# A change to a kernel

A Trainium2 kernel in raw Bass. Each change is traced through the code before it is run; then its result is given, and at the end why.

## The inputs

From the reference program:

~~~python
kernel_name = 'mk_decoder_preln_d2_seqx_r8_2e7b72'
~~~

The reference program's inputs, by name, type and shape:

~~~text
x: float32 [128, 64, 128]
ctx_1024: float32 [128, 64, 128]
mask_BxSxS2_ff0: float32 [128, 64, 64]
L0_attn_Wq: float32 [128, 1024]
L0_attn_Wkv: float32 [128, 128]
L0_attn_Wout: float32 [1024, 128]
L0_attn_bout: float32 [128]
L0_attn_rel_emb: float32 [32, 16]
L0_xattn_Wq: float32 [128, 128]
L0_xattn_bq: float32 [128]
L0_xattn_Wk: float32 [128, 128]
L0_xattn_bk: float32 [128]
L0_xattn_Wv: float32 [128, 128]
L0_xattn_bv: float32 [128]
L0_xattn_Wo: float32 [128, 128]
L0_xattn_bo: float32 [128]
L0_ffn_clip_x: float32 [1]
L0_ffn_clip_down: float32 [1]
L0_ffn_w_gate: float32 [352, 128]
L0_ffn_w_up: float32 [352, 128]
L0_ffn_w_down: float32 [128, 352]
L1_attn_norm1_w: float32 [128]
L1_attn_norm2_w: float32 [128]
L1_attn_g_wq: float32 [128, 128]
L1_attn_g_kv_down: float32 [128, 32]
L1_attn_g_k_up: float32 [32, 32]
L1_attn_g_v_up: float32 [32, 32]
L1_attn_g_wo: float32 [128, 128]
L1_attn_l_wq: float32 [128, 128]
L1_attn_l_wk: float32 [128, 32]
L1_attn_l_wv: float32 [128, 32]
L1_attn_l_wo: float32 [128, 128]
L1_xattn_Wq: float32 [128, 1024]
L1_xattn_bq: float32 [1024]
L1_xattn_Wk: float32 [128, 1024]
L1_xattn_bk: float32 [1024]
L1_xattn_Wv: float32 [128, 1024]
L1_xattn_bv: float32 [1024]
L1_xattn_Wo: float32 [1024, 128]
L1_xattn_bo: float32 [128]
L1_ffn_weight: float32 [128, 128]
L1_ffn_aux_weight1: float32 [128, 128]
L1_ffn_aux_weight2: float32 [128, 128]
L1_ffn_bias: float32 [128]
~~~

## The kernel

This version passes the check below. Parts that the changes do not touch are left out, as marked.

~~~python
from contextlib import ExitStack
import numpy as np
import concourse.bass as bass
from concourse import mybir
F32 = mybir.dt.float32
BF16 = mybir.dt.bfloat16
ALU = mybir.AluOpType
ACT = mybir.ActivationFunctionType
AX = mybir.AxisListType
P = 128
D = 128
S = 64
HEADS = 16
DH = 64
HD = 8
# ... lines 16 to 26 left out
CONSTS = {}
def constants():
    cols, at = [], 0
    def put(name, a):
        nonlocal at
        full = np.zeros((P, a.shape[1]), np.float32)
        full[:a.shape[0]] = a
        CONSTS[name] = (at, a.shape[0], a.shape[1])
        cols.append(full)
        at += a.shape[1]
    put("ident", np.eye(P, dtype=np.float32))
# ... lines 38 to 60 left out
def after(eng, sem, t, back=0, per=1):
    if isinstance(t, int) and t - back < 0:
        return
    eng.wait_ge(sem, (t - back + 1) * per)
def gate(k, eng):
    eng.sem_inc(k["gates"], 1)
def landed(eng, sems, t, s, back=0):
    if isinstance(t, int) and t - back < 0:
        return
    eng.wait_ge(sems[s], (t - s - back) * 8 + 16)
def skewed(eng, n, pieces, unroll=2, whole_blocks=False):
    deepest = max(lag for lag, _ in pieces)
    start = min(-(-(deepest + 4) // unroll) * unroll, n)
    def step(u, parity):
        for lag, piece in pieces:
            t = u - lag
            if not isinstance(t, int) or 0 <= t < n:
                piece(t, (parity - lag) % unroll)
    for u in range(start):
        step(u, u % unroll)
    if start < n:
        if whole_blocks:
            eng.addr_align(256, max_nops=0)
        with eng.Fori(start // unroll, n // unroll) as i:
            for m in range(unroll):
                step(i * unroll + m, m)
    for u in range(n, n + deepest):
        step(u, u % unroll)
def tile_of(tensor, t):
    return tensor[:, t * D:(t + 1) * D] if isinstance(t, int) else tensor[:, bass.ds(t * D, D)]
# ... lines 91 to 95 left out
def const(k, name):
    at, rows, width = CONSTS[name]
    return k["constant"][0:rows, at:at + width]
def allocator(nc, ctx, prefix):
    def sb(name, shape, dt=F32):
        return ctx.enter_context(nc.sbuf_tensor(f"{prefix}_{name}", shape, dt))
    def ps(name, dt=F32):
        return ctx.enter_context(nc.psum_tensor(f"{prefix}_{name}", [P, 2048 // (4 if dt == F32 else 2)], dt))
    def sem(name):
        handle = ctx.enter_context(nc.semaphore(f"{prefix}_{name}"))
        USED.add(handle.num)
        return handle
# ... lines 108 to 121 left out
    sb, _, _ = allocator(k["nc"], res, "late")
# ... lines 123 to 128 left out
def load_late_weights(k, sp, loaded):
    dr = k["dram"]
# ... lines 131 to 134 left out
    for to, frm in parts:
        sp.dma_start(to, frm, allow_slow_non_contiguous=True).then_inc(loaded, 16)
    sp.wait_ge(loaded, 16 * len(parts))
def setup(k, res, first):
    nc, dr = k["nc"], k["dram"]
    sb, _, _ = allocator(nc, res, "w")
    k["constant"] = sb("constant", [P, CW])
    k["X"] = sb("x", [P, k["NT"] * D])
    k["H"] = sb("h", [P, k["NT"] * D])
# ... lines 144 to 173 left out
    with ExitStack() as ctx:
        sb, ps, sem = allocator(nc, ctx, "prep")
# ... lines 176 to 200 left out
        ident = const(k, "ident")
        loads = []
        def load(dst, src):
            loads.append((dst, src))
        load(k["constant"][:, :], dr["constants"])
        load(rel[:, :], dr["L0_attn_rel_emb"])
        load(k["a_wq"][:, :], dr["L0_attn_Wq"])
        for c in range(2):
            load(k["a_wkk"][:, c, :], dr["L0_attn_Wkv"][:, 0:DH])
        load(k["a_wv"][:, :], dr["L0_attn_Wkv"][:, DH:2 * DH])
        load(k["a_wo"][:, :, :], dr["L0_attn_Wout"].rearrange("(c p) n -> p c n", p=P))
        load(xwo[:, :, :], dr["L1_xattn_Wo"].rearrange("(c p) n -> p c n", p=P))
        load(k["l_bias"][:, :], dr["L1_ffn_bias"].rearrange("(p a) -> p a", a=1))
        for n, name in enumerate(("L0_attn_bout", "L0_xattn_bo", "L1_xattn_bo")):
            load(rows[0:1, n, :], dr[name].rearrange("(a n) -> a n", a=1))
        for name, dst in (("L0_xattn_Wq", "cwq"), ("L0_xattn_Wk", "cwk"), ("L0_xattn_Wv", "cwv"),
                          ("L0_xattn_Wo", "cwo"), ("L1_ffn_weight", "lw"),
                          ("L1_ffn_aux_weight1", "la1"), ("L1_ffn_aux_weight2", "la2")):
            load(sq[dst][:, :], dr[name])
        for name, dst in (("L0_xattn_bq", k["c_bq"]), ("L0_xattn_bk", k["c_bk"])):
            load(dst[:, :], dr[name].rearrange("(p a) -> p a", a=1))
        load(cbv[:, :], dr["L0_xattn_bv"].rearrange("(p a) -> p a", a=1))
        for n, name in enumerate(("L0_ffn_clip_x", "L0_ffn_clip_down")):
            load(k["f_clip"][:, n:n + 1], dr[name].rearrange("(a n) -> a n", a=1).to_broadcast([P, 1]))
        for n, name in enumerate(("L0_ffn_w_gate", "L0_ffn_w_up")):
            for c, (f0, fn) in enumerate(FCH):
                load(fw[0:fn, 3 * n + c, 0:D], dr[name][f0:f0 + fn, :])
        load(fw[:, 6, :], dr["L0_ffn_w_down"])
        for n, name in enumerate(("L1_attn_norm1_w", "L1_attn_norm2_w")):
            load(nw[:, n:n + 1], dr[name].rearrange("(p a) -> p a", a=1))
        load(raw_s[0][:, 0:D], dr["L1_attn_g_wq"])
        load(kvd[:, :], dr["L1_attn_g_kv_down"])
        load(kvup[:, 0:32], dr["L1_attn_g_k_up"])
        load(kvup[:, 32:64], dr["L1_attn_g_v_up"])
        load(raw_s[1][:, 0:D], dr["L1_attn_l_wq"])
        load(raw_s[1][:, D:D + 32], dr["L1_attn_l_wk"])
        load(raw_s[1][:, D + 32:D + 64], dr["L1_attn_l_wv"])
        for n, name in enumerate(("L1_attn_g_wo", "L1_attn_l_wo")):
            for pair in range(2):
                for q in range(4):
                    load(k["s_wo"][n][pair * 64 + q * 16:pair * 64 + q * 16 + 16, :],
                         dr[name][pair * 64:pair * 64 + 64, :].rearrange("(g r d) c -> r g d c", g=2, d=HD)[q])
        load(xbv[:, :], dr["L1_xattn_bv"].rearrange("(c p) -> p c", p=P))
        with nc.Block() as block:
            @block.sync
            def _(sp):
                sp.dma_start(*loads[0]).then_inc(first_loaded, 16)
                for to, frm in loads[2::2]:
                    sp.dma_start(to, frm, allow_slow_non_contiguous=True).then_inc(loaded, 16)
                for c0 in range(0, k["NT"], 8):
                    n = min(8, k["NT"] - c0)
                    sp.dma_start(k["X"][:, c0 * D:(c0 + n) * D].rearrange("p (t d) -> p t d", d=D),
                                 dr["x"].rearrange("(t p) d -> p t d", p=P)[:, c0:c0 + n, :]).then_inc(x_loaded, 16)
                sp.wait_ge(loaded, 16 * (len(loads) - 2))
                sp.wait_ge(x_loaded, 16 * -(-k["NT"] // 8))
# ... lines 256 to 271 left out
            def _(pe):
# ... lines 273 to 282 left out
                for n, name in enumerate(("cwq", "cwk", "cwv", "cwo")):
                    pe.transpose(pa[:, n * D:(n + 1) * D], sq[name][:, :], ident)
                pe.transpose(pb[:, 0:D], sq["lw"][:, :], ident)
                pe.transpose(pb[0:32, D:2 * D], kvd[:, :], ident).then_inc(tposed, 1)
# ... lines 287 to 300 left out
                for n in range(6):
                    fn = FCH[n % 3][1]
                    bank = pf if n < 3 else pg
                    pe.transpose(bank[:, (n % 3) * D:(n % 3) * D + fn], fq[0:fn, n, 0:D], ident[0:fn, 0:fn])
                for c, (f0, fn) in enumerate(FCH):
                    pe.transpose(ph[0:fn, c * D:(c + 1) * D], fq[:, 6, f0:f0 + fn], ident)
                pe.matmul(ph[:, 3 * D:4 * D], k["ones"][:, :], fdiag[:, :], start=True, stop=True).then_inc(fT, 1)
            @block.vector
            def _(dve):
# ... lines 310 to 312 left out
                for e in range(2):
                    for n, bank in enumerate((pc, pd)):
                        src = bank[:, :].rearrange("p (j h e) -> p h j e", h=8, e=2)[:, :, :, e]
                        dve.scalar_tensor_tensor(out=k["a_bias"][:, e, :, n * 32:n * 32 + 32], in0=src, scalar=float(DH) ** 0.5,
# ... lines 317 to 354 left out
                dve.tensor_scalar(fdiag[:, :], ident, fscale[:, 6:7], None, ALU.mult).then_inc(fd, 1)
# ... lines 356 to 370 left out
def new_norm(nc, ctx, prefix):
    sb, ps, sem = allocator(nc, ctx, prefix + "n")
    return {"stats": sb("stats", [P, 2, 6]), "mv": sb("mv", [P, 2, 2]), "ve": sb("ve", [P, 2]), "rstd": sb("rstd", [P, 2]),
            "xn": sb("xn", [P, 2, D]), "xT": sb("xT", [P, 2, P]),
            "stats_done": sem("stats"), "mv_done": sem("mean_var"), "ve_done": sem("var_eps"), "rstd_done": sem("rstd"),
            "xn_done": sem("normed"), "xT_psum": sem("xT_psum"), "xT_done": sem("xT")}
def norm_measure(k, norm, dve, src, t, s):
    dve.bn_stats(norm["stats"][:, s, :], src).then_inc(norm["stats_done"], 1)
# ... lines 379 to 388 left out
def norm_apply(norm, dve, src, t, s):
    after(dve, norm["rstd_done"], t)
    after(dve, norm["xT_psum"], t, 2)
    dve.tensor_scalar(norm["xn"][:, s, :], src, norm["mv"][:, s, 0:1], norm["rstd"][:, s:s + 1],
                      ALU.subtract, ALU.mult).then_inc(norm["xn_done"], 1)
def wide_self_attention(k):
    nc, NT, X = k["nc"], k["NT"], k["X"]
    ident = const(k, "ident")
    scale = float(DH) ** -0.5
    with ExitStack() as ctx:
        sb, ps, sem = allocator(nc, ctx, "sa")
        norm = new_norm(nc, ctx, "sa")
# ... lines 401 to 410 left out
        misc = ps("misc")
# ... lines 412 to 415 left out
        q_psum, q_done, kv_psum, k_done, v_done = sem("q_psum"), sem("q"), sem("kv_psum"), sem("k"), sem("v")
# ... lines 417 to 420 left out
        with nc.Block() as block:
            @block.tensor
            def _(pe):
                def turn(t, four):
# ... lines 425 to 427 left out
                    after(pe, v_done, t, 1, per=3)
                    pe.transpose(misc[:, 0:P], norm["xn"][:, s, :], ident).then_inc(norm["xT_psum"], 1)
                def key_value(t, four):
                    s = four % 2
                    xT = norm["xT"]
                    after(pe, norm["xT_done"], t)
                    pe.matmul(misc[:, P:2 * P], k["a_wkk"][:, :, :].rearrange("p a b -> p (a b)"), xT[:, s, :], start=True, stop=True)
                    pe.matmul(misc[:, 2 * P:2 * P + DH], xT[:, s, :], k["a_wv"][:, :], start=True, stop=True).then_inc(kv_psum, 1)
                def queries(t, four):
                    s = four % 2
                    for b in range(2):
# ... lines 439 to 443 left out
                        last.then_inc(q_psum, 1)
                def scores(t, four):
# ... lines 446 to 449 left out
                    for ch in range(8):
                        for e in range(2):
                            for b in range(2):
                                r, i = slice(e * 64, e * 64 + 64), slice(b * 64, b * 64 + 64)
                                last = pe.matmul(qs[e][i, ch * S:(ch + 1) * S], qT[r, s, ch, i], kT[r, s, i], start=True, stop=True)
                    last.then_inc(s_psum, 1)
                def turn_probs(t, four):
                    s = four % 2
                    after(pe, prob_done, t)
                    for e in range(2):
                        after(pe, p_done, t, 1, per=2)
                        for m in range(4):
                            last = pe.transpose(pp[e][:, m * P:(m + 1) * P],
                                                sc[:, s, e, 2 * m:2 * m + 2, :].rearrange("p a b -> p (a b)"), ident)
                        last.then_inc(p_psum, 1)
                def attend(t, four):
                    s = four % 2
                    after(pe, v_done, t, per=3)
# ... lines 468 to 470 left out
                    for b in range(2):
                        for u in range(2):
                            for e in range(2):
                                r = slice(u * 64, u * 64 + 64)
# ... lines 475 to 484 left out
                skewed(pe, NT, [(2, scores), (1, turn), (4, attend), (1, key_value), (1, queries), (3, turn_probs), (4, output)], 4)
            @block.scalar
            def _(act):
                def turned(t, four):
                    s = four % 2
                    after(act, norm["xT_psum"], t)
                    after(act, q_psum, t, 2, per=2)
                    act.activation(norm["xT"][:, s, :], misc[:, 0:P], ACT.Copy).then_inc(norm["xT_done"], 1)
                def key_value(t, four):
# ... lines 494 to 496 left out
                    act.activation(kT[:, s, :], misc[:, P:2 * P], ACT.Copy).then_inc(k_done, 1)
                    after(act, o_psum, t, 4)
                    act.activation(vx[:, four, 0, :], misc[:, 2 * P:2 * P + DH], ACT.Copy).then_inc(v_done, 1)
                    for r in range(2):
                        act.activation(vx[r * 64:r * 64 + 64, four, 1, :], misc[64 - r * 64:128 - r * 64, 2 * P:2 * P + DH],
                                       ACT.Copy).then_inc(v_done, 1)
                def queries(t, four):
                    s = four % 2
                    after(act, s_psum, t, 2)
                    for b in range(2):
                        act.wait_ge(q_psum, t * 2 + b + 1)
                        act.activation(qT[:, s, 4 * b:4 * b + 4, :].rearrange("p c i -> p (c i)"), qs[b][:, :], ACT.Copy).then_inc(q_done, 1)
# ... lines 509 to 512 left out
                def probsT(t, four):
                    s = four % 2
                    after(act, o_psum, t, 2)
                    for e in range(2):
                        act.wait_ge(p_psum, t * 2 + e + 1)
                        act.activation(pt[:, s, e, :, :, :].rearrange("p m b i -> p (m b i)"), pp[e][:, :], ACT.Copy).then_inc(p_done, 1)
                def outT(t, four):
# ... lines 520 to 522 left out
                    for u in range(2):
                        act.activation(oT[:, s, u, :, :].rearrange("p m i -> p (m i)"), oo[u][:, :], ACT.Copy).then_inc(o_done, 1)
                skewed(act, NT, [(1, turned), (4, outT), (1, key_value), (1, queries), (2, exponent), (3, probsT)], 4)
            @block.vector
            def _(dve):
# ... lines 528 to 559 left out
                skewed(dve, NT, [(5, residual), (0, measure), (2, softmax), (0, apply), (4, copy_x), (2, sums)], 4)
            @block.gpsimd
            def _(pool):
                def rsqrt(t, four):
                    norm_rsqrt(k, norm, pool, t, four % 2)
                def normalise(t, four):
                    s = four % 2
                    after(pool, inv_done, t)
                    v = sc[:, s, :, :, :].rearrange("p e c j -> p (e c) j")
                    pool.tensor_tensor(v, v, bcast(rs[:, s, :], 2, S), ALU.mult).then_inc(prob_done, 1)
                skewed(pool, NT, [(0, rsqrt), (2, normalise)], 4)
def wide_cross_attention(k):
    nc, NT, X = k["nc"], k["NT"], k["X"]
    ident = const(k, "ident")
    scale = float(DH) ** -0.5
    with ExitStack() as ctx:
        sb, ps, sem = allocator(nc, ctx, "xa")
        norm = new_norm(nc, ctx, "xa")
        last = new_norm(nc, ctx, "la")
        th = sb("th", [P, 2, P])
# ... lines 580 to 586 stand in the diff
        vx = sb("vx", [P, 4, 2, 4, 2, DH])
        sc = sb("sc", [P, 2, 2, 8, S])
        mx = sb("mx", [P, 2, 16])
        sm = sb("sm", [P, 2, 16])
        rs = sb("rs", [P, 2, 16])
        pt = sb("pt", [P, 2, 2, 4, 2, S])
        oT = sb("oT", [P, 2, 2, 4, P])
        xb = sb("xb", [P, 2, D])
        misc = ps("misc")
        qs = [ps("qs0"), ps("qs1")]
        pp = [ps("pp0"), ps("pp1")]
# ... lines 598 to 604 stand in the diff
        p_psum, p_done, o_psum, o_done = sem("probsT_psum"), sem("probsT"), sem("outT_psum"), sem("outT")
        y_psum, xb_done, x_done = sem("y_psum"), sem("x_plus_bias"), sem("x")
        with nc.Block() as block:
# ... lines 608 to 617 stand in the diff
                    to = to[t * P:(t + 1) * P, :] if isinstance(t, int) else to[bass.ds(t * P, P), :]
                    sp.dma_start(to, out[:, s, :]).then_inc(stored[s], 16)
                skewed(sp, NT, [(0, load), (10, store)])
                for s in range(2):
                    sp.wait_ge(stored[s], 16 * len(range(s, NT, 2)))
            @block.tensor
            def _(pe):
# ... lines 625 to 636 stand in the diff
                    after(pe, last["xT_done"], t, 1)
                    after(pe, tanh_done, t, 2)
                    pe.transpose(misc[:, 2 * P:3 * P], last["xn"][:, s, :], ident).then_inc(last["xT_psum"], 1)
                def product(t, four):
                    s = four % 2
                    after(pe, last["xT_done"], t)
                    after(pe, tanh_done, t, 1)
                    pe.matmul(misc[:, 3 * P:4 * P], k["l_w"][:, :], last["xT"][:, s, :], start=True, stop=True).then_inc(product_psum, 1)
                def turn_back(t, four):
                    s = four % 2
                    after(pe, tanh_done, t)
                    after(pe, out_done, t, 1)
                    pe.wait_ge(x_done, min(t + 5, NT) if isinstance(t, int) else t + 5)
# ... lines 650 to 656 stand in the diff
                        for r in range(2):
                            b = (r + order) % 2
                            final = pe.matmul(oo[order][r * 64:r * 64 + 64, :].rearrange("p (m c) -> p m c", m=4),
                                             cT[:, s, b * 64:b * 64 + 64], wv[:, :, r, :], start=True, stop=True)
                        final.then_inc(v_psum, 1)
                def queries(t, four):
                    s = four % 2
                    after(pe, norm["xT_done"], t)
                    for b in range(2):
                        after(pe, shifted, t, 1, per=2)
                        for c in range(4):
                            ch = 4 * b + c
                            final = pe.matmul(qs[b][:, c * P:(c + 1) * P], k["x_wq"][:, ch * P:(ch + 1) * P],
                                             norm["xT"][:, s, :], start=True, stop=True)
# ... lines 671 to 677 stand in the diff
                            ch = 4 * b + c
                            final = pe.matmul(pp[b][:, c * P:(c + 1) * P], k["x_wk"][:, ch * P:(ch + 1) * P],
                                             cT[:, s, :], start=True, stop=True)
                        final.then_inc(k_psum, 1)
                def scores(t, four):
                    s = four % 2
                    after(pe, q_done, t, per=2)
                    after(pe, k_done, t, per=2)
                    gate(k, pe)
                    for ch in range(8):
                        for e in range(2):
                            for b in range(2):
                                r, i = slice(e * 64, e * 64 + 64), slice(b * 64, b * 64 + 64)
                                final = pe.matmul(qs[e][i, ch * S:(ch + 1) * S], qT[r, s, ch, i], kT[r, s, ch, i], start=True, stop=True)
                    final.then_inc(s_psum, 1)
                def turn_probs(t, four):
                    s = four % 2
                    after(pe, prob_done, t)
                    pe.wait_ge(k_done, 2 * (min(t + 2, NT) if isinstance(t, int) else t + 2))
                    for e in range(2):
                        for m in range(4):
                            final = pe.transpose(pp[e][:, m * P:(m + 1) * P],
                                                sc[:, s, e, 2 * m:2 * m + 2, :].rearrange("p a b -> p (a b)"), ident)
                        final.then_inc(p_psum, 1)
                def attend(t, four):
                    s = four % 2
                    after(pe, p_done, t, per=2)
                    pe.wait_ge(v_done, 2 * (min(t + 3, NT) if isinstance(t, int) else t + 3))
                    gate(k, pe)
                    for m in range(4):
                        for b in range(2):
                            for u in range(2):
                                for e in range(2):
                                    r = slice(u * 64, u * 64 + 64)
                                    final = pe.matmul(oo[u][e * 64:e * 64 + 64, (2 * m + b) * S:(2 * m + b + 1) * S],
                                                     vx[r, four, (b + u) % 2, m, e, :], pt[r, s, e, m, b, :], start=True, stop=True)
                    final.then_inc(o_psum, 1)
                def output(t, four):
                    s = four % 2
                    after(pe, o_done, t, per=2)
                    after(pe, x_done, t, 1)
                    after(pe, out_done, t, 6)
                    for n in range(8):
                        final = pe.matmul(yy[:, 0:D], oT[:, s, n % 2, n // 2, :], k["x_wo"][:, n, :], start=(n == 0), stop=(n == 7))
                    final.then_inc(y_psum, 1)
                skewed(pe, NT, [(2, scores), (1, turn), (6, turn_last), (7, product), (3, turn_probs), (1, values), (1, queries), (3, attend),
                                (1, keys), (3, output), (8, turn_back)], 4, whole_blocks=True)
            @block.scalar
# ... lines 726 to 736 stand in the diff
                    after(act, last["xT_psum"], t)
                    after(act, product_psum, t, 1)
                    act.activation(last["xT"][:, s, :], misc[:, 2 * P:3 * P], ACT.Copy).then_inc(last["xT_done"], 1)
                def tanh(t, four):
                    s = four % 2
                    after(act, product_psum, t)
                    after(act, back_psum, t, 2)
                    act.activation(th[:, s, :], misc[:, 3 * P:4 * P], ACT.Tanh, bias=k["l_bias"][:, 0:1]).then_inc(tanh_done, 1)
                def values(t, four):
                    after(act, o_psum, t, 4)
                    for order in range(2):
                        act.wait_ge(v_psum, t * 2 + order + 1)
                        act.activation(vx[:, four, order, :, :, :].rearrange("p m e d -> p (m e d)"), oo[order][:, :], ACT.Copy).then_inc(v_done, 1)
                def exponent(t, four):
                    s = four % 2
                    after(act, shifted, t, per=2)
                    act.activation(sc[:, s, :, :, :], sc[:, s, :, :, :], ACT.Exp, scale=scale).then_inc(exp_done, 1)
                def probsT(t, four):
                    s = four % 2
                    after(act, o_psum, t, 2)
                    for e in range(2):
                        act.wait_ge(p_psum, t * 2 + e + 1)
                        act.activation(pt[:, s, e, :, :, :].rearrange("p m b i -> p (m b i)"), pp[e][:, :], ACT.Copy).then_inc(p_done, 1)
                def outT(t, four):
# ... lines 761 to 763 left out
                    for u in range(2):
                        act.activation(oT[:, s, u, :, :].rearrange("p m i -> p (m i)"), oo[u][:, :], ACT.Copy).then_inc(o_done, 1)
                skewed(act, NT, [(1, turned), (6, turned_last), (7, tanh), (3, probsT), (1, values), (2, exponent), (3, outT)], 4)
            @block.vector
            def _(dve):
# ... lines 769 to 772 left out
                def queries(t, four):
                    s = four % 2
                    after(dve, s_psum, t, 2)
                    for b in range(2):
                        dve.wait_ge(q_psum, t * 2 + b + 1)
                        dve.tensor_tensor(qT[:, s, 4 * b:4 * b + 4, :], qs[b][:, :].rearrange("p (c i) -> p c i", c=4),
                                          bcast(k["x_bq"][:, 4 * b:4 * b + 4], 2, P), ALU.add).then_inc(q_done, 1)
                def keys(t, four):
                    s = four % 2
                    after(dve, s_psum, t, 2)
                    for b in range(2):
                        dve.wait_ge(k_psum, t * 2 + b + 1)
# ... lines 785 to 820 left out
                def finish(t, four):
                    s = four % 2
                    after(dve, back_psum, t)
                    landed(dve, stored, t, s, 2)
                    dve.tensor_tensor(out[:, s, :], yy[:, 2 * P:3 * P], tile_of(X, t), ALU.add).then_inc(out_done, 1)
                skewed(dve, NT, [(4, residual), (9, finish), (2, softmax), (0, measure), (5, measure_last), (3, copy_x), (2, sums),
                                 (1, queries), (0, apply), (5, apply_last), (1, keys)], 4)
            @block.gpsimd
            def _(pool):
# ... lines 830 to 838 left out
                skewed(pool, NT, [(0, rsqrt), (5, rsqrt_last), (2, normalise)], 4)
def narrow_cross_attention(k):
    nc, NT, X = k["nc"], k["NT"], k["X"]
    ident = const(k, "ident")
    quarter = const(k, "head_of_quarter")
    scale = float(HD) ** -0.5
    with ExitStack() as ctx:
        sb, ps, sem = allocator(nc, ctx, "ca")
        norm = new_norm(nc, ctx, "ca")
        cx = sb("cx", [P, 2, D])
        xcT = sb("xcT", [P, 2, 2 * P])
        mask = sb("mask", [P, 2, S])
        qT = sb("qT", [P, 2, P])
        kT = sb("kT", [P, 2, P])
        kz = sb("kz", [P, 2, 4, P])
        vz = sb("vz", [P, 4, 2, 4, 64])
        vo = sb("vo", [P, 2, 32])
        sc = sb("sc", [P, 4, HEADS, S])
        mx = sb("mx", [P, 2, HEADS])
        pt = sb("pt", [P, 2, 8, P])
        rden = sb("rden", [P, 2, P])
        oT = sb("oT", [P, 2, P])
        xb = sb("xb", [P, 2, D])
        off = sb("off", [P, 2])
        m1, m2 = ps("m1"), ps("m2")
        pp = [ps("pp0"), ps("pp1")]
        ss = ctx.enter_context(nc.psum_tensor("ca_ss", [P, 4, 512], F32))
# ... lines 866 to 871 stand in the diff
        v_done, s_psum, biased, max_done, shifted = (sem("v"), sem("scores_psum"), sem("scores"), sem("row_max"), sem("shifted"))
        exp_done, p_psum, p_done, a_psum, inv_done, o_done = (sem("exp"), sem("probsT_psum"), sem("probsT"),
                                                              sem("outT_psum"), sem("inverse"), sem("outT"))
        y_psum, xb_done, x_done, off_done = sem("y_psum"), sem("x_plus_bias"), sem("x"), sem("offset")
        with nc.Block() as block:
            @block.sync
            def _(sp):
                def load(t, s):
                    at = slice(t * P, (t + 1) * P) if isinstance(t, int) else bass.ds(t * P, P)
                    after(sp, xT_psum, t, 2)
# ... lines 882 to 888 stand in the diff
                    s = four % 2
                    after(pe, norm["xn_done"], t)
                    landed(pe, ctx_in, t, s)
                    after(pe, xT_done, t, 1)
                    after(pe, x_done, t, 7)
                    pe.transpose(m1[:, 0:P], norm["xn"][:, s, :], ident).then_inc(norm["xT_psum"], 1)
                    pe.transpose(m1[:, P:2 * P], cx[:, s, :], ident).then_inc(xT_psum, 1)
                def project(t, four):
                    s = four % 2
                    after(pe, xT_done, t)
                    after(pe, q_done, t, 1)
                    after(pe, k_done, t, 1)
                    after(pe, v_done, t, 1, per=4)
                    pe.matmul(m2[:, 0:P], k["c_wq"][:, :], xcT[:, s, 0:P], start=True, stop=True)
                    pe.matmul(m2[:, P:2 * P], k["c_wk"][:, :], xcT[:, s, P:2 * P], start=True, stop=True)
                    pe.matmul(m2[:, 2 * P:3 * P], xcT[:, s, P:2 * P], k["c_wv"][:, :], start=True, stop=True).then_inc(qkv_psum, 1)
                def scores(t, four):
                    s = four % 2
                    after(pe, q_done, t)
# ... lines 908 to 911 left out
                    for g in range(4):
                        for b in range(2):
                            r, i = slice(g * 32, g * 32 + 32), slice(b * 64, b * 64 + 64)
                            last = pe.matmul(ss[i, g, 0:256], qT[r, s, i], kz[r, s, :, i], start=True, stop=True)
                    last.then_inc(s_psum, 1)
                def attend(t, four):
                    s = four % 2
                    after(pe, v_done, t, per=4)
                    after(pe, p_done, t, per=2)
                    after(pe, o_done, t, 1)
                    pe.wait_ge(biased, min(t + 4, NT) * 2 if isinstance(t, int) else (t + 4) * 2)
                    gate(k, pe)
                    for b in range(2):
                        for q in range(2):
                            for c in range(4):
                                i = slice(b * 64, b * 64 + 64)
# ... lines 928 to 934 left out
                def turn_probs(t, four):
                    after(pe, exp_done, t)
                    for b in range(2):
                        after(pe, p_done, t, 1, per=2)
                        for n in range(4):
                            h = 8 * b + 2 * n
                            last = pe.transpose(pp[b][:, n * P:(n + 1) * P],
                                                sc[:, four, h:h + 2, :].rearrange("p a b -> p (a b)"), ident)
                        last.then_inc(p_psum, 1)
                def output(t, four):
                    s = four % 2
                    after(pe, o_done, t)
                    after(pe, x_done, t, 1)
                    pe.wait_ge(xT_done, min(t + 7, NT) if isinstance(t, int) else t + 7)
                    pe.matmul(m1[:, 2 * P:3 * P], oT[:, s, :], k["c_wo"][:, :], start=True, stop=True).then_inc(y_psum, 1)
                pe.wait_ge(zeroed, 2)
                pe.wait_ge(one, 4)
                skewed(pe, NT, [(3, scores), (2, project), (1, turn), (6, attend), (5, turn_probs), (7, output)], 4)
            @block.scalar
            def _(act):
                def turned(t, four):
# ... lines 956 to 961 stand in the diff
                    after(act, qkv_psum, t)
                    after(act, kz_done, t, 2)
                    act.activation(kT[:, s, :], m2[:, P:2 * P], ACT.Identity, bias=k["c_bk"][:, 0:1]).then_inc(k_done, 1)
                    after(act, s_psum, t, 2)
                    act.activation(qT[:, s, :], m2[:, 0:P], ACT.Identity, bias=k["c_bq"][:, 0:1], scale=scale).then_inc(q_done, 1)
                def values(t, four):
                    after(act, a_psum, t, 4)
                    for r in range(2):
                        for b in range(2):
                            act.activation(vz[r * 64:r * 64 + 64, four, b, :, :].rearrange("p c (q w) -> p (c q) w", q=2)[:, :, r * HD:r * HD + HD],
                                           m2[b * 64:b * 64 + 64, 2 * P:3 * P].rearrange("p (n e d) -> p n e d", e=2, d=HD)[:, :, r, :],
                                           ACT.Copy).then_inc(v_done, 1)
                def exponent(t, four):
                    after(act, shifted, t)
                    act.activation(sc[:, four, :, :], sc[:, four, :, :], ACT.Exp).then_inc(exp_done, 1)
                def probsT(t, four):
                    s = four % 2
                    after(act, a_psum, t, 2)
                    for b in range(2):
                        act.wait_ge(p_psum, t * 2 + b + 1)
                        act.activation(pt[:, s, 4 * b:4 * b + 4, :].rearrange("p a b -> p (a b)"), pp[b][:, :], ACT.Copy).then_inc(p_done, 1)
                def apply(t, four):
                    s = four % 2
                    after(act, off_done, t)
                    after(act, norm["xT_psum"], t, 2)
# ... lines 987 to 990 left out
                skewed(act, NT, [(2, queries_keys), (1, turned), (2, values), (4, exponent), (5, probsT), (0, apply)], 4)
            @block.vector
            def _(dve):
# ... lines 994 to 1001 left out
                def softmax(t, four):
                    s = four % 2
                    landed(dve, mask_in, t, s)
# ... lines 1005 to 1028 left out
                for e in range(2):
                    for q in range(2):
                        at = (2 * q + e) * HD
                        dve.memset(vo[e * 64:e * 64 + 64, q, at:at + HD], 1.0).then_inc(one, 1)
                skewed(dve, NT, [(8, residual), (0, measure), (3, softmax), (6, normalise), (0, offset)], 4)
            @block.gpsimd
            def _(pool):
# ... lines 1036 to 1049 left out
                skewed(pool, NT, [(4, shift), (0, rsqrt), (2, blocks), (6, copy_x)], 4)
def ffn(k):
    nc, NT, X, H = k["nc"], k["NT"], k["X"], k["H"]
    ident = const(k, "ident")
    NG = NT // GROUP
    GW = GROUP * P
    with ExitStack() as ctx:
        sb, ps, sem = allocator(nc, ctx, "ff")
        HT = sb("hidden", [P, 3, NT * P])
# ... lines 1059 to 1085 left out
        with nc.Block() as block:
            @block.scalar
            def _(act):
                act.activation(sig[:, :], k["f_clip"][:, :], ACT.Exp, scale=-1.0).then_inc(e_done, 1)
                act.activation(identb[:, :], ident, ACT.Copy)
# ... lines 1091 to 1095 left out
                skewed(act, NG, [(2, apply)], 4)
            @block.vector
            def _(dve):
# ... lines 1099 to 1112 left out
                def largest(g, s):
                    after(dve, normed, g, per=GROUP)
                    cols = slice(g * GW, (g + 1) * GW) if isinstance(g, int) else bass.ds(g * GW, GW)
                    to = xmax[:, g:g + 1] if isinstance(g, int) else xmax[:, bass.ds(g, 1)]
                    dve.tensor_reduce(to, H[:, cols], AX.X, ALU.max, apply_absolute_value=True).then_inc(top_done, 1)
                skewed(dve, NG, [(2, offsets), (0, statistics), (4, largest), (0, mean_variance)], 4)
# ... lines 1119 to 1126 left out
            def _(pool):
# ... lines 1128 to 1134 left out
                skewed(pool, NG, [(0, rsqrt)], 4)
                pool.wait_ge(top_done, NG + 1)
                pool.partition_all_reduce(alltop[:, 0:1], top[:, 0:1], P, bass.bass_isa.ReduceOp.max).then_inc(all_done, 1)
        with ExitStack() as c2:
# ... lines 1139 to 1146 left out
            r1, r2, q_done, t_psum, t_done = sem2("rounded"), sem2("clipped"), sem2("quantised"), sem2("xT_psum"), sem2("xT")
            g_psum, u_psum, s_done, h_done = sem2("gate_psum"), sem2("up_psum"), sem2("silu"), sem2("hidden")
            top2, all2 = sem2("top"), sem2("all_top")
            def group_of(tensor, g):
                return tensor[:, g * GW:(g + 1) * GW] if isinstance(g, int) else tensor[:, bass.ds(g * GW, GW)]
            with nc.Block() as block:
                @block.vector
                def _(dve):
# ... lines 1155 to 1158 left out
                    def hidden(c):
                        f0, fn = FCH[c]
                        def piece(g, s):
                            dve.wait_ge(u_psum, g * 3 + c + 1)
                            dve.wait_ge(s_done, g * 3 + c + 1)
                            cols = slice(g * GW, (g + 1) * GW) if isinstance(g, int) else bass.ds(g * GW, GW)
# ... lines 1165 to 1167 left out
                    def largest(g, s):
                        cols = slice(g * GW, (g + 1) * GW) if isinstance(g, int) else bass.ds(g * GW, GW)
                        at = slice(g, g + 1) if isinstance(g, int) else bass.ds(g, 1)
                        after(dve, h_done, g, per=3)
                        dve.tensor_reduce(amax[:, at, 0:2].rearrange("p g c -> p (g c)"), HT[:, 0:2, cols], AX.X, ALU.max, apply_absolute_value=True)
                        dve.tensor_reduce(amax[0:96, at, 2], HT[0:96, 2, cols], AX.X, ALU.max, apply_absolute_value=True).then_inc(top2, 1)
                    skewed(dve, NG, [(5, hidden(0)), (2, integers), (5, hidden(1)), (5, hidden(2)), (6, largest)], 4)
# ... lines 1175 to 1180 left out
                def _(pool):
# ... lines 1182 to 1185 left out
                    skewed(pool, NG, [(1, clipped)], 4)
                    pool.wait_ge(top2, NG + 1)
                    pool.partition_all_reduce(alltop[:, 1:2], top[:, 1:2], P, bass.bass_isa.ReduceOp.max).then_inc(all2, 1)
                @block.tensor
                def _(pe):
# ... lines 1191 to 1203 left out
                    skewed(pe, NG, [(3, turn), (4, products)], 4)
                @block.scalar
                def _(act):
                    def scaled(g, s):
                        after(act, q_done, g, 4)
                        act.activation(xr[:, s, :], group_of(H, g), ACT.Copy, bias=MAGIC, scale=sinv[:, 0:1]).then_inc(r1, 1)
                    def turned(g, s):
                        after(act, t_psum, g)
                        after(act, u_psum, g, 2, per=3)
                        act.activation(xqT[:, s % 2, :], tp[s % 2][:, 0:GW], ACT.Copy).then_inc(t_done, 1)
# ... lines 1214 to 1218 left out
                    skewed(act, NG, [(3, turned), (0, scaled), (4, silu)], 4)
        with ExitStack() as c3:
# ... lines 1221 to 1226 left out
            with nc.Block() as block:
                @block.vector
                def _(dve):
                    def clip_high(g, s):
                        cols = slice(g * GW, (g + 1) * GW) if isinstance(g, int) else bass.ds(g * GW, GW)
# ... lines 1232 to 1246 left out
                    skewed(dve, NG, [(0, clip_high), (3, scale_down), (0, clip_low), (3, residual_x)])
                @block.scalar
                def _(act):
                    def integers(g, s):
                        after(act, r2, g, per=3)
                        after(act, y_psum, g, 2)
                        for c, (f0, fn) in enumerate(FCH):
                            act.activation(hq[0:fn, s, c, :], hr[0:fn, s, c, :], ACT.Copy, bias=-MAGIC).then_inc(q_done, 1)
                    skewed(act, NG, [(1, integers)])
                @block.tensor
                def _(pe):
# ... lines 1258 to 1265 left out
                    skewed(pe, NG, [(2, down)])
def narrow_self_attention(k, local):
    nc, NT, X, H = k["nc"], k["NT"], k["X"], k["H"]
    ident = const(k, "ident")
# ... lines 1270 to 1275 left out
    with ExitStack() as ctx:
        sb, ps, sem = allocator(nc, ctx, "lo" if local else "gl")
# ... lines 1278 to 1296 left out
        misc, qkv, tq, tk, av, yy = ps("misc"), ps("qkv"), ps("tq"), ps("tk"), ps("av"), ps("yy")
# ... lines 1298 to 1304 left out
        with nc.Block() as block:
            if not local:
                @block.sync
                def _(sp):
                    load_late_weights(k, sp, late_loaded)
            @block.tensor
            def _(pe):
                def turn(t, four):
# ... lines 1313 to 1315 left out
                    pe.transpose(misc[:, 0:P], hn[:, s, :], ident).then_inc(sg["hT_psum"], 1)
# ... lines 1317 to 1323 left out
                def turn_queries_keys(t, four):
# ... lines 1325 to 1328 left out
                    for r in range(4):
                        pe.transpose(tq[0:32, r * P:(r + 1) * P], qn[:, s, r, :, :].rearrange("p g d -> p (g d)"), ident)
                    pe.transpose(tk[0:32, 0:P], kn[:, s, :, :].rearrange("p g d -> p (g d)"), ident).then_inc(sg["qkT_psum"], 1)
# ... lines 1332 to 1352 left out
                def turn_out(t, four):
# ... lines 1354 to 1356 left out
                    pe.transpose(yy[:, 0:P], o[:, s, :, :].rearrange("p h d -> p (h d)"), ident).then_inc(sg["outT_psum"], 1)
# ... lines 1358 to 1363 left out
                skewed(pe, NT, [(4, turn_queries_keys), (6, turn_out), (2, project), (5, attend), (6, output), (1, turn), (4, scores)], 4)
            @block.scalar
            def _(act):
                def turned(t, four):
# ... lines 1368 to 1370 left out
                    act.activation(hT[:, s, :], misc[:, 0:P], ACT.Copy).then_inc(sg["hT"], 1)
                def values(t, four):
# ... lines 1373 to 1375 left out
                    for b in range(2):
                        for e in range(2):
                            act.activation(vz[e * 64:e * 64 + 64, four, :, b, e, 0:HD],
                                           qkv[b * 64:b * 64 + 64, D + 32:D + 64].rearrange("p (n e d) -> p n e d", n=2, e=2)[:, :, e, :],
                                           ACT.Copy).then_inc(sg["v"], 1)
                def queriesT(t, four):
# ... lines 1382 to 1384 left out
                    act.activation(qT[0:32, s, :, :, :].rearrange("p b r i -> p r b i"),
                                   tq[0:32, :].rearrange("p (r b i) -> p r b i", r=4, b=2), ACT.Copy).then_inc(sg["qT"], 1)
                def key_blocks(t, four):
# ... lines 1388 to 1390 left out
                    for g in range(KVG):
                        act.activation(kz[0:32, s, :, g, :], tk[0:32, 0:P].rearrange("p (b j) -> p b j", b=2), ACT.Copy,
# ... lines 1393 to 1400 left out
                def outT(t, four):
                    s = four % 2
                    after(act, sg["outT_psum"], t)
                    act.activation(oT[:, s, :], yy[:, 0:P], ACT.Copy).then_inc(sg["outT"], 1)
                act.wait_ge(sg["ones"], 2)
                skewed(act, NT, [(4, queriesT), (6, outT), (4, key_blocks), (2, values), (1, turned), (4, exponent)], 4)
            @block.vector
            def _(dve):
# ... lines 1409 to 1515 left out
                for n in range(2):
                    for b in range(2):
                        dve.tensor_copy(qT[64:P, n, b, :, :], bcast(ident[64:P, 64:P], 1, 4)).then_inc(sg["masked"], 1)
# ... lines 1519 to 1521 left out
                if local:
                    skewed(dve, NT, [(4, qk_apply), (7, residual), (0, rms_measure), (1, rms_apply), (7, residual_x), (0, rms_mean),
                                     (2, rotate), (0, rms_square), (2, rotate_sum), (0, rms_epsilon), (2, qk_measure),
                                     (5, invert_sums), (2, qk_sum), (5, divide), (2, qk_epsilon)], 4)
                else:
                    skewed(dve, NT, [(6, qk_apply), (9, residual), (0, hidden), (1, normed_hidden), (3, rms_apply), (0, hidden_mean),
                                     (2, rms_measure), (0, hidden_epsilon), (2, rms_mean), (4, rotate), (2, rms_square),
                                     (4, rotate_sum), (2, rms_epsilon), (4, qk_measure), (7, invert_sums), (4, qk_sum),
                                     (7, divide), (4, qk_epsilon)], 4)
            @block.gpsimd
            def _(pool):
                def rsqrt(t, four):
                    s = four % 2
                    after(pool, sg["var_eps"], t)
                    after(pool, sg["hidden"], t, 2)
                    pool.tensor_tensor(rstd[:, s:s + 1], ve[:, s:s + 1], k["neg_half"][:, 0:1], ALU.pow).then_inc(sg["rstd"], 1)
                def rms_rsqrt(t, four):
                    s = four % 2
                    after(pool, sg["rms_ve"], t)
                    after(pool, sg["normed"], t, 2)
                    pool.tensor_tensor(rms[:, s:s + 1], ms[:, s:s + 1], k["neg_half"][:, 0:1], ALU.pow).then_inc(sg["rms"], 1)
                def qk_rsqrt(t, four):
                    s = four % 2
                    after(pool, sg["qk_mse"], t)
                    after(pool, sg["qkn"], t, 2, per=2)
                    pool.tensor_tensor(qk_r[:, s, :], qk_ms[:, s, :], k["neg_half"][:, 0:NQK], ALU.pow).then_inc(sg["qk_r"], 1)
                shift = 0 if local else 2
                front = [] if local else [(0, rsqrt)]
# ... lines 1550 to 1555 stand in the diff
    with ExitStack() as resident:
        with ExitStack() as first:
            setup(k, resident, first)
            clear_semaphores(nc)
            phases[0]()
            clear_semaphores(nc)
        for n, p in enumerate(phases[1:], 1):
            if n == 3:
                late_weights(k, resident)
            p()
            clear_semaphores(nc)
def kernel(**inputs):
    import concourse.bacc as bacc
    from concourse.bass_utils import run_bass_kernel_spmd as run
    nc = bacc.Bacc("TRN2", target_bir_lowering=False, num_devices=1)
    arrays, dram = {}, {}
    for name, a in list(inputs.items()) + [("constants", constants())]:
        a = np.ascontiguousarray(a)
        if a.ndim == 3:
            a = a.reshape(-1, a.shape[-1])
        arrays[f"in_{name}_dram"] = a
        dram["mask" if name.startswith("mask") else name] = nc.dram_tensor(
            f"in_{name}_dram", a.shape, mybir.dt.from_np(a.dtype), kind="ExternalInput").ap()
    shape = inputs["x"].shape
    tokens = shape[0] * shape[1]
    dram["out"] = nc.dram_tensor("out_dram", (tokens, D), F32, kind="ExternalOutput").ap()
    build(nc, dram, tokens // P)
    r = run(nc, [arrays], core_ids=[0])
    return r.results[0]["out_dram"].reshape(shape)
~~~

## The check

Each version is built for the chip and then run in the instruction-level simulator with its race detector on. The run must end, and the outputs must be finite and agree with the reference within bounds. A version can fail by a data race, a semaphore race, a deadlock, NaN or inf, wrong values, a read of memory that it has not written, or a refusal by the build. The simulator fills memory that was never written with NaN and refuses most reads of bytes that still belong to an earlier tile.

## Change 1, to the kernel above

~~~diff
--- before.py
+++ after.py
@@ -580,7 +580,6 @@
         out = sb("out", [P, 2, D])
         product_psum, tanh_done, back_psum, out_done = sem("product_psum"), sem("tanh"), sem("back_psum"), sem("out")
         stored = [sem(f"stored{s}") for s in range(2)]
-        cx = sb("cx", [P, 2, D])
         cT = sb("cT", [P, 2, P])
         qT = sb("qT", [P, 2, 8, P])
         kT = sb("kT", [P, 2, 8, P])
@@ -598,7 +597,6 @@
         oo = [ps("oo0"), ps("oo1")]
         yy = ps("yy")
         ctx_in = [sem(f"ctx_in{s}") for s in range(2)]
-        cT_psum, cT_done = sem("cT_psum"), sem("cT")
         q_psum, q_done, k_psum, k_done, v_psum, v_done = sem("q_psum"), sem("q"), sem("k_psum"), sem("k"), sem("v_psum"), sem("v")
         s_psum, max_done, shifted = sem("scores_psum"), sem("row_max"), sem("shifted")
         exp_done, sum_done, inv_done, prob_done = sem("exp"), sem("row_sum"), sem("inverse"), sem("probs")
@@ -608,10 +606,10 @@
             @block.sync
             def _(sp):
                 def load(t, s):
-                    after(sp, cT_psum, t, 2)
-                    src = k["dram"]["ctx_1024"]
-                    src = src[t * P:(t + 1) * P, :] if isinstance(t, int) else src[bass.ds(t * P, P), :]
-                    sp.dma_start(cx[:, s, :], src).then_inc(ctx_in[s], 16)
+                    after(sp, k_psum, t, 2, per=2)
+                    after(sp, v_psum, t, 2, per=2)
+                    at = slice(t * P, (t + 1) * P) if isinstance(t, int) else bass.ds(t * P, P)
+                    sp.dma_start(cT[:, s, :], k["ctxT"][at, :]).then_inc(ctx_in[s], 16)
                 def store(t, s):
                     after(sp, out_done, t)
                     to = k["dram"]["out"]
@@ -625,12 +623,10 @@
                 def turn(t, four):
                     s = four % 2
                     after(pe, norm["xn_done"], t)
-                    landed(pe, ctx_in, t, s)
                     after(pe, norm["xT_done"], t, 1)
                     after(pe, last["xT_done"], t, 6)
                     after(pe, tanh_done, t, 7)
                     pe.transpose(misc[:, 0:P], norm["xn"][:, s, :], ident).then_inc(norm["xT_psum"], 1)
-                    pe.transpose(misc[:, P:2 * P], cx[:, s, :], ident).then_inc(cT_psum, 1)
                 def turn_last(t, four):
                     s = four % 2
                     after(pe, last["xn_done"], t)
@@ -650,7 +646,7 @@
                     pe.transpose(yy[:, 2 * P:3 * P], th[:, s, :], ident).then_inc(back_psum, 1)
                 def values(t, four):
                     s = four % 2
-                    after(pe, cT_done, t)
+                    landed(pe, ctx_in, t, s)
                     after(pe, o_done, t, 3, per=2)
                     wv = k["x_wv"][:, :].rearrange("p (m u c) -> p m u c", m=4, u=2)
                     for order in range(2):
@@ -671,7 +667,7 @@
                         final.then_inc(q_psum, 1)
                 def keys(t, four):
                     s = four % 2
-                    after(pe, cT_done, t)
+                    landed(pe, ctx_in, t, s)
                     for b in range(2):
                         after(pe, p_done, t, 2, per=2)
                         for c in range(4):
@@ -726,11 +722,10 @@
             def _(act):
                 def turned(t, four):
                     s = four % 2
-                    after(act, cT_psum, t)
+                    after(act, norm["xT_psum"], t)
                     after(act, last["xT_psum"], t, 5)
                     after(act, product_psum, t, 6)
-                    after(act, k_psum, t, 2, per=2)
-                    act.activation(cT[:, s, :], misc[:, P:2 * P], ACT.Copy).then_inc(cT_done, 1)
+                    after(act, q_psum, t, 2, per=2)
                     act.activation(norm["xT"][:, s, :], misc[:, 0:P], ACT.Copy).then_inc(norm["xT_done"], 1)
                 def turned_last(t, four):
                     s = four % 2
@@ -866,6 +861,7 @@
         num, den = ss[:, 0, 256:384], ss[:, 0, 384:512]
         ctx_in = [sem(f"ctx_in{s}") for s in range(2)]
         mask_in = [sem(f"mask_in{s}") for s in range(2)]
+        kept = [sem(f"kept{s}") for s in range(2)]
         zeroed, one = sem("zeroed"), sem("ones")
         xT_psum, xT_done, qkv_psum, q_done, k_done, kz_done = (sem("xcT_psum"), sem("xcT"), sem("qkv_psum"), sem("q"),
                                                                sem("k"), sem("k_blocks"))
@@ -882,7 +878,13 @@
                     sp.dma_start(cx[:, s, :], k["dram"]["ctx_1024"][at, :]).then_inc(ctx_in[s], 16)
                     after(sp, biased, t, 2, per=2)
                     sp.dma_start(mask[:, s, :], k["dram"]["mask"][at, :]).then_inc(mask_in[s], 16)
-                skewed(sp, NT, [(0, load)])
+                def keep(t, s):
+                    at = slice(t * P, (t + 1) * P) if isinstance(t, int) else bass.ds(t * P, P)
+                    after(sp, xT_done, t)
+                    sp.dma_start(k["ctxT"][at, :], xcT[:, s, P:2 * P]).then_inc(kept[s], 16)
+                skewed(sp, NT, [(2, keep), (0, load)])
+                for s in range(2):
+                    sp.wait_ge(kept[s], 16 * len(range(s, NT, 2)))
             @block.tensor
             def _(pe):
                 def turn(t, four):
@@ -956,6 +958,7 @@
                     s = four % 2
                     after(act, xT_psum, t)
                     after(act, qkv_psum, t, 2)
+                    landed(act, kept, t, s, 2)
                     act.activation(xcT[:, s, :], m1[:, 0:2 * P], ACT.Copy).then_inc(xT_done, 1)
                 def queries_keys(t, four):
                     s = four % 2
@@ -1550,6 +1553,7 @@
                 skewed(pool, NT, front + [(shift, rms_rsqrt), (2 + shift, qk_rsqrt)], 4)
 def build(nc, dram, tiles):
     k = {"nc": nc, "dram": dram, "NT": tiles}
+    k["ctxT"] = nc.dram_tensor("ctxT_kept", (tiles * P, D), F32, kind="Internal").ap()
     phases = [lambda: wide_self_attention(k), lambda: narrow_cross_attention(k), lambda: ffn(k),
               lambda: narrow_self_attention(k, 0), lambda: narrow_self_attention(k, 1),
               lambda: wide_cross_attention(k)]
~~~

### Trace

1. The hunks in order.
- Wide cross: SBUF buffer `cx` is dropped, and `cT` stays at [P, 2, P].
- Wide cross: semaphores `cT_psum` and `cT_done` are dropped.
- Sync `load`: it now writes `cT[:, s, :]` from DRAM `ctxT`, after `k_psum` and `v_psum` of t-2.
- PE `turn`: the `landed` wait and the context transpose into `misc[:, P:2P]` go.
- PE `values` (banks `oo`) and `keys` (banks `pp`): the wait on `cT_done` becomes `landed(pe, ctx_in, t, s)`.
- ACT `turned`: it waits on `norm["xT_psum"]` and on `q_psum` of t-2, and the `cT` copy goes.
- Narrow cross: semaphores `kept[0..1]`, a sync piece `keep` that stores `xcT[:, s, P:2P]` to `ctxT`, closing waits, and an ACT wait on `kept` in `turned`.
- `build`: an Internal DRAM tensor `ctxT_kept` of (tiles*P, D).

2. Does the DRAM tensor hold what the later phase reads? `keep` stores the 128 x 128 transposed context of tile t into rows t*P to t*P+P. `load` reads the same rows into `cT[:, s, :]`, fp32 on both sides, with no cast and no PSUM operand. The narrow phase ends with `sp.wait_ge(kept[s], 16 * len(range(s, NT, 2)))`, so both slots have landed before the wide phase starts. These bytes are written before they are read.

3. Is `xcT` overwritten under the store? `keep(0)` waits for `xT_done` >= 1. `turned(2)` waits `landed(act, kept, 2, 0, 2)` = (2-0-2)*8+16 = 16, which is the store of tile 0. For t=3, s=1, the value is (3-1-2)*8+16 = 16 on `kept[1]`. For t=4 it is 32. Stores on one slot cannot overlap, since `turned(t)` stands between store t-2 and store t. Could this lock? At sync step u, `keep(u-2)` comes before `load(u)`. It needs ACT `turned(u-2)`, which needs load u-2 (already issued) and keep u-4. The dependence runs backwards only.

4. Wide `load` against readers of `cT`: load(2) waits for `k_psum` >= 2 and `v_psum` >= 2. PE increments each twice per tile, so both `values(0)` and `keys(0)` have finished reading slot 0. `landed(pe, ctx_in, 2, 0)` = 32, the second DMA on that semaphore. The second is issued only after PE passed the first wait, so partial increments of two DMAs cannot mix. Stores at lag 10 depend on `finish` of earlier tiles and do not need the following load.

5. ACT `turned` writes `norm["xT"]` slot s. Its old reader is `queries(t-2)`, and `after(act, q_psum, t, 2, per=2)` asks for 2(t-1) increments, both halves of that tile. For t=2 this is 2. The old wait on `k_psum` covered `cT` as well, which ACT no longer writes.

6. Bank `misc`: can ACT read it while PE writes? At step u PE does `turn(u-1)`, `turn_last(u-6)`, `product(u-7)`. ACT `turned(u-1)` still waits for `last["xT_psum"]` of u-6 and `product_psum` of u-7, so it starts after all three. The next `turn(u)` waits for `xT_done` u-1, `last["xT_done"]` u-6 and `tanh_done` u-7. The bank stays ordered.

7. Removed waits next: `after(pe, cT_done, t)` in `keys`. The `pp` banks are read by DVE `keys(t-1)` and ACT `probsT(t-2)`. In step u, `scores(u-2)` precedes `keys(u-1)` on PE and waits for `k_done` of u-2, while `after(pe, p_done, t, 2, per=2)` covers the ACT read. For keys(1) at step 2, scores(0) asks for `k_done` >= 2. `cT_done` was not needed here.

8. `after(pe, cT_done, t)` in `values`. PE writes `oo[0]` and `oo[1]`; ACT `values(t-1)` copies them to `vx` and raises `v_done`. What holds `values(t)` back until that copy is over? Its own waits are `landed` (DMA only) and `o_done` of t-3. In steady state, `attend(u-3)` in step u waits for `v_done` >= 2*(t+3) = 2u, tiles 0 to u-1, and PE reaches `values(u)` only in step u+1. So from values(3) at step 4 on, attend(0) of step 3 has waited for `v_done` >= 6.

9. The first trips have no attend. values(2) runs at step 3, after `turn_probs(0)`, which waits for `prob_done(0)`. That follows Pool `normalise`, whose data come from ACT `exponent(0)` at ACT step 2. The ACT list puts `values` (1) before `exponent` (2), so ACT `values(1)` is ahead of it in the strict FIFO. values(2) therefore has a chain.

10. values(1) runs at PE step 2. The pieces before it in that step are scores(0), which waits for `q_done` >= 2 and `k_done` >= 2, and turn(1), which waits for `xn_done` >= 2 and `norm["xT_done"]` >= 1. `q_done` and `k_done` come from DVE work on `qs` and `pp`. `xT_done` >= 1 is ACT `turned(0)`, which ACT runs before its `values(0)`. The negative-back waits vanish: `o_done` for t=1, back 3, returns at once. `landed` for t=1, s=1 is 16, and load(1) has no wait. Nothing names `v_done(0)`.

11. Did the old wait supply it? `cT_done` >= 2 comes from ACT `turned(1)` at ACT step 2, queued behind ACT `values(0)` of step 1. It ordered the two reads of `oo` ahead of values(1). `queries(1)` still waits for `xT_done` >= 2, but the PE list has `(1, values), (1, queries)`, so it comes too late.

12. The effect: PE `values(1)` can write `oo[0]` or `oo[1]` while ACT `values(0)` copies the same 2 KiB bank. The Trainium skill's PSUM page states that a TensorE write against a ScalarE read of one bank and quadrant is a collision, and that the hardware does not arbitrate. Could hidden norm or DVE `keys` lines carry an ACT dependence? The printed chain is DVE, Pool and PE only; the unprinted lines are not guessed at.

13. Weighing: the DRAM round trip, both slot recycles and bank `misc` are ordered. The single gap is at the start of the last phase, between ACT `values(0)` reading `oo` and PE `values(1)` writing it. Timing may give right numbers, but nothing orders the pair, so the race detector is expected to report a data race.

Verdict before the run: it fails with a data race (chance of passing: 8 in 100).

### Result

The version failed with a data race.

~~~text
PsumBankConflict: PSUM bank conflict (core 0): PE WRITE(xa_oo0) and the earlier Activation READ(xa_oo0) both use PSUM bank 5, partitions 0-31, and nothing orders them: the earlier instruction is Activation instruction #3360 and engine PE is only synchronized with Activation instructions through #3359.
Prior Instruction I-13900 : ACT Activation wait:S[xa_v_psum]>=1 out=[dt.float32@xa_vx_set:[[4096, 128], [1, 512]]] in=[dt.float32@xa_oo0_set:[[512, 128], [1, 512]], 0, 1, 0] func=ActivationFunctionType.Copy  update:S[xa_v]++1
Current Instruction I-11776 :  PE Matmult wait:S[xa_ctx_in1]>=16 out=[dt.float32@xa_oo0_set:[[512, 64], [1, 512]]] in=[dt.float32@late_x_wv_set:[[1024, 128], [256, 4], [1, 128]], dt.float32@xa_cT_set+128:[[256, 128], [1, 64]]] start_tensor_calc=True stop_tensor_calc=True tile_size=(128, 64) tile_position=(0, 0) 
~~~

## Trying a fix

Steps 10 to 12 found this. The Activation read of `xa_oo0`, #3360 with its wait `xa_v_psum`>=1, is `values(0)`; the PE write with `xa_ctx_in1`>=16 is `values(1)`. PE's knowledge ends at #3359. `values` needs `v_done` of t-1; `keys` stays covered by step 7.

~~~diff
--- before.py
+++ after.py
@@ -648,4 +648,5 @@
                     s = four % 2
                     landed(pe, ctx_in, t, s)
+                    after(pe, v_done, t, 1, per=2)
                     after(pe, o_done, t, 3, per=2)
                     wv = k["x_wv"][:, :].rearrange("p (m u c) -> p m u c", m=4, u=2)
~~~

For t=1 the new wait asks for `v_done` >= 2, which is both copies of `values(0)`; later trips ask for 2t. The new risk is a deadlock: ACT `values(t-1)` needs `v_psum` of t-1 and `o_psum` of t-5, both issued in earlier PE steps, as is what the ACT pieces queued ahead need from PE. No memory or semaphore is added. A second fault hidden behind this one remains possible, but the printed waits for `misc`, `pp` and `cT` look complete. Chance of passing: 92 in 100.

The patched version passed the check.

The run confirms, for the simulator only, since the patched version was not run on a chip, that the `v_done` wait removes the unordered pair. It cures the fault and keeps the DRAM round trip. By steps 8 and 9, it adds order only at `values(1)`, whose first writes to `oo[0]` now wait for the copy of `oo[1]` too. That `pp` is covered rests partly on left-out DVE lines. No other printed place needs mending.

## Why change 1 failed

The rule is in the Trainium skill's PSUM page: a TensorE write must not meet a ScalarE read in one bank and quadrant. Before the change, `after(pe, cT_done, t)` kept it, because ACT's in-order queue put `turned(1)` behind `values(0)`. By that page an overlap on a chip raises `PSUM_COLLISION` and can spoil the read. Whether these two overlap in time on a chip was not run.

The trace in hindsight. The verdict before the run was right. Steps 10 and 11 decided it, and both hold. Step 12 is false in "The printed chain is DVE, Pool and PE only": PE also takes `norm["xT_done"]` >= 1 from ACT `turned(0)`, as step 10 itself says; that chain stops one ACT instruction short. The result settles step 12's doubt about unprinted lines: none orders the pair. Steps 7 and 9 rest partly on left-out lines, the DVE increment of `k_done` and the link from `exponent` to `normalise`. The pass of the patched version agrees with steps 2 to 6, for the simulator only. The trace named no second fault, and the run showed none.

To carry over. When a change drops a wait on an engine's semaphore or puts another wait in its place, list every earlier read and write on that engine's in-order queue that the old wait also covered, and check that each one that a later access conflicts with is still ordered some other way. Check the first trips by hand, where `after` with a negative index emits no wait.
